# A change to a kernel

A Trainium2 kernel in raw Bass. Each change is traced through the code before it is run; then its result is given, and at the end why.

## The kernel

This version passes the check below. Parts that the changes do not touch are left out, as marked.

~~~python
import math
from contextlib import ExitStack
import concourse.bass as bass
from concourse import mybir
F32 = mybir.dt.float32
BF16 = mybir.dt.bfloat16
U32 = mybir.dt.uint32
ALU = mybir.AluOpType
ACT = mybir.ActivationFunctionType
AX = mybir.AxisListType
P = 128
LAMBDA_INIT = 0.8 - 0.6 * math.exp(-0.3 * (2 - 1))
# ... lines 13 to 17 left out
class Chain:
    def __init__(self, eng, sem, base=0):
        self.eng, self.sem, self.n, self.base = eng, sem, 0, base
    def link(self, ins):
        self.n += 1
        ins.then_inc(self.sem, 1)
        self.eng.wait_ge(self.sem, self.base + self.n)
def from_(t, lo):
    return not isinstance(t, int) or t >= lo
def over_pairs(eng, lo, hi, body, width=2):
    for s in range(lo, hi):
        body(s, s % width)
def layer_norm(nc, tag, X, XN, XNT, ident, NT, x_loaded=None, on_pool=None, on_pe=None, on_sync=None,
               tp=None, on_dve=None):
    with ExitStack() as ctx:
# ... lines 33 to 39 left out
        dve_step = nc.alloc_semaphore(f"{tag}_dve_step")
        var_ready = nc.alloc_semaphore(f"{tag}_var_ready")
        sd_ready = nc.alloc_semaphore(f"{tag}_sd_ready")
        xn_ready = nc.alloc_semaphore(f"{tag}_xn_ready")
        tp_ready = nc.alloc_semaphore(f"{tag}_tp_ready")
        tp_free = nc.alloc_semaphore(f"{tag}_tp_free")
        block = ctx.enter_context(nc.Block())
        if on_pool is not None:
            @block.gpsimd
            def _(pool):
                on_pool()
        if on_sync is not None:
            @block.sync
            def _(sp):
                on_sync(sp)
        @block.vector
        def _(dve):
            chain = Chain(dve, dve_step)
            if on_dve is not None:
                on_dve()
            for t in range(NT):
                if x_loaded is not None and t % 4 == 0:
                    dve.wait_ge(x_loaded[t // 4], 16)
                last = nc.vector.bn_stats(stats[:, t, :], X[:, t, :])
            chain.link(last)
            for t in range(NT):
                last = nc.vector.bn_aggr(mv[:, t, :], stats[:, t, :])
            chain.link(last)
            nc.vector.tensor_scalar_add(ve[:], mv[:, :, 1], LN_EPS).then_inc(var_ready, 1)
            dve.wait_ge(sd_ready, 1)
            chain.link(nc.vector.reciprocal(rstd[:], sd[:]))
            for t in range(NT):
                nc.vector.tensor_scalar(XN[:, t, :], X[:, t, :], mv[:, t, 0:1], rstd[:, t:t + 1],
                                        ALU.subtract, ALU.mult).then_inc(xn_ready, 1)
        @block.scalar
        def _(act):
            act.wait_ge(var_ready, 1)
            nc.scalar.activation(sd[:], ve[:], ACT.Sqrt).then_inc(sd_ready, 1)
            for q in range(NT // 4):
                act.wait_ge(tp_ready, q + 1)
                nc.scalar.activation(XNT[:, q * 512:(q + 1) * 512], tp[:, q % 2, :], ACT.Copy).then_inc(tp_free, 1)
        @block.tensor
        def _(pe):
            for t in range(NT):
                q = t // 4
                if t % 4 == 0 and q >= 2:
                    pe.wait_ge(tp_free, q - 1)
                pe.wait_ge(xn_ready, t + 1)
                last = nc.tensor.transpose(tp[:, q % 2, (t % 4) * P:(t % 4 + 1) * P], XN[:, t, :], ident[:])
                if t % 4 == 3:
                    last.then_inc(tp_ready, 1)
                if on_pe is not None and t % 4 == 3 and q:
                    pe.wait_ge(tp_free, q)
                    for j in range(4 * q - 4, 4 * q):
                        on_pe(j)
            if on_pe is not None:
                pe.wait_ge(tp_free, NT // 4)
                for j in range(NT - 4, NT):
                    on_pe(j)
def diff_attention(nc, X, W3, ident, identb, io, scratch, load_next):
    NB, NTOK, D, H, HS = 2, 1024, 128, 16, 8
    NT = NB * NTOK // P
# ... lines 102 to 111 left out
    with ExitStack() as ctx:
        def sb(name, shape, dt=F32):
            return ctx.enter_context(nc.sbuf_tensor(name, shape, dt))
        def sem(name):
            return nc.alloc_semaphore(name)
# ... lines 117 to 122 left out
        turned_over = nc.alloc_semaphore("a_turned_over")
        QS, KS = (W3[:, i * half:(i + 1) * half].bitcast(BF16).rearrange("p (s h n) -> p s h n", s=NQ, h=2)
                  for i in range(2))
        g_loaded = [nc.alloc_semaphore(f"g_loaded{i}") for i in range(NQ)]
        parts_stored = [nc.alloc_semaphore(f"a_parts_stored{b}") for b in range(NB)]
# ... lines 128 to 138 left out
        with ExitStack() as c2:
# ... lines 140 to 142 left out
            w_turned = nc.alloc_semaphore("a_w_turned")
# ... lines 144 to 148 left out
            w_loaded = nc.alloc_semaphore("a_w_loaded")
            x_loaded = [nc.alloc_semaphore(f"a_x_loaded{i}") for i in range(4)]
# ... lines 151 to 156 left out
            with ExitStack() as c3:
                XN = c3.enter_context(nc.sbuf_tensor("a_XN", [P, NT, D], F32))
                vpad = nc.alloc_semaphore("a_vpad")
                rows_set = nc.alloc_semaphore("a_rows_set")
                mask_zero = nc.alloc_semaphore("a_mask_zero")
                def load_inputs(sp):
                    xv = io["x"].rearrange("b (t p) d -> p (b t) d", p=P)
                    for c in range(4):
                        sp.dma_start(X[:, 4 * c:4 * c + 4, :], xv[:, 4 * c:4 * c + 4, :]).then_inc(x_loaded[c], 16)
# ... lines 166 to 170 left out
                def fill_rows():
                    nc.gpsimd.memset(maskb[:], 0.0).then_inc(mask_zero, 1)
                    nc.gpsimd.wait_ge(mask_zero, 1)
                    nc.gpsimd.affine_select(out=maskb[:], in_=maskb[:], compare_op=ALU.is_ge, fill=NEG, base=0,
                                            pattern=[[0, 4], [-1, P]], channel_multiplier=1).then_inc(rows_set, 1)
# ... lines 176 to 182 left out
            def s2(name):
                return nc.alloc_semaphore(name)
# ... lines 185 to 189 left out
            with nc.Block() as block:
                @block.tensor
                def _(pe):
                    pe.wait_ge(w_loaded, 16 * 9)
                    pe.wait_ge(w_turned, 1)
                    for n, (att, qk, b, c) in enumerate(items):
                        if n >= 3:
                            pe.wait_ge(rest_ready, n - 2)
                        nc.tensor.matmul(pp[:, n % 3, :], WP[:, 2 * att + qk, :],
                                         XNT[:, b * NTOK + c * 512:b * NTOK + c * 512 + 512],
                                         start=True, stop=True).then_inc(qk_ready, 1)
                        t = n
                        if t >= 2:
                            pe.wait_ge(v_free, t - 1)
                        nc.tensor.matmul(pv[:, t % 2, 0:2 * P], XNT[:, t * P:(t + 1) * P], WV[:],
                                         start=True, stop=True).then_inc(v_ready, 1)
                @block.scalar
                def _(act):
                    act.wait_ge(lsum_ready, 1)
                    nc.scalar.activation(le[:], ls[:], ACT.Exp).then_inc(lexp_ready, 1)
                    for n in range(len(items) + 1):
                        if n < len(items):
                            act.wait_ge(qk_ready, n + 1)
                            nc.scalar.activation(part_of(n, 0), pp[:, n % 3, :], ACT.Copy).then_inc(p0_ready, 1)
                        if n:
                            act.wait_ge(rest_ready, n)
                            nc.scalar.activation(part_of(n - 1, 1), rest[:, (n - 1) % 3, :], ACT.Copy)\
                              .then_inc(p1_ready, 1)
                @block.vector
                def _(dve):
# ... lines 220 to 225 left out
                    nc.vector.reduce_sum(ls[:], lp[:], AX.X).then_inc(lsum_ready, 1)
# ... lines 227 to 229 left out
                    for n in range(len(items)):
# ... lines 231 to 233 left out
                        nc.vector.tensor_tensor(rest[:, n % 3, :], pp[:, n % 3, :], part_of(n, 0),
                                                ALU.subtract).then_inc(rest_ready, 1)
# ... lines 236 to 244 left out
                def _(pool):
                    for n in range(len(items)):
                        pool.wait_ge(p1_ready, n + 1)
                        nc.gpsimd.tensor_tensor(part_of(n, 2), rest[:, n % 3, :], part_of(n, 1),
                                                ALU.subtract).then_inc(p2_ready, 1)
                @block.sync
                def _(sp):
                    sp.wait_ge(rows_set, 1)
                    for dst, src in ((identx, identb), (maskx, maskb)):
                        for base in HALF:
                            sp.dma_start(dst[64 - base:128 - base], src[base:base + 64]).then_inc(turned_over, 16)
                    for n, (att, qk, b, c) in enumerate(items):
                        if c == 0:
                            continue
                        sp.wait_ge(p2_ready, n + 1)
                        for part in range(3):
                            dst = QK[qk, part, :, b * 8:(b + 1) * 8, :, att, :]
                            sp.dma_start(dst.rearrange("d g h n -> d (g h) n"), parts[:, n // 2, part])\
                              .then_inc(parts_stored[b], 16)
                        if n == len(items) // 2 + 3:
                            sp.wait_ge(parts_stored[0], NSTORED)
                            load_operands(sp, 0, 0)
        with ExitStack() as c2:
            def s2(name):
                return nc.alloc_semaphore(name)
# ... lines 270 to 324 left out
            with nc.Block() as block:
                @block.sync
                def _(sp):
                    sp.wait_ge(const_s, 1)
                    def m_store(g):
                        sp.wait_ge(s1_free, slot_of["turn", g, 0] + 1)
                        for a, base in enumerate(HALF):
                            for t in range(2):
                                sp.dma_start(QS[base + KR + t:base + KR + t + 1, g % NQ]
                                             .rearrange("o h (k q) -> o (h k) q", q=P),
                                             mrow[2 * KB * a:2 * KB * (a + 1), t]).then_inc(m_rows, 16)
                    load_operands(sp, 1, 1)
                    load_operands(sp, 2, 2)
                    sp.wait_ge(parts_stored[1], NSTORED)
                    m_store(0)
                    for g in range(1, G):
                        m_store(g)
                        if g + 2 < G:
                            sp.wait_ge(s2_done, g * N2 * U)
                            load_operands(sp, g + 2, (g + 2) % NQ)
# ... lines 345 to 448 left out
                def _(act):
                    for b in range(NB):
                        act.wait_ge(parts_stored[b], NSTORED)
                    def sums_out(g, c):
                        act.wait_ge(pv_done, g * N2 + (N2 if c else END0 + 1))
                        nc.scalar.activation(OT[:, g, c * 512:(c + 1) * 512], PV[:], ACT.Copy).then_inc(pv_free, 1)
                    for n in range(G * N2):
                        g, i = divmod(n, N2)
                        for u in range(U):
                            j = n * U + u
                            act.wait_ge(s2_done, j + 1)
                            if n >= 4 and u == 0:
                                act.wait_ge(pv_done, n - 3 + (1 if (n - 4) % N2 == 2 else 0))
                            nc.scalar.activation(PB[:, j % NPB, :], S2[:, j % 3, :], ACT.Exp, scale=SC).then_inc(exp_done, 1)
                        if i == END0 + VALUE_LAG:
                            sums_out(g, 0)
                        if i == VALUE_LAG - 1 and g:
                            sums_out(g - 1, 1)
                    sums_out(G - 1, 1)
                @block.gpsimd
                def _(pool):
                    for g in range(G):
                        for i, k in masked:
                            n = g * N2 + i
                            pool.wait_ge(exp_done, (n + 1) * U)
                            first, col = n * U % NPB, t2[i][k][3]
                            tri = PB[:, first:first + U, col:col + P]
                            nc.gpsimd.affine_select(out=tri, in_=tri, compare_op=ALU.is_ge, fill=0.0, base=0,
                                                    pattern=[[0, U], [1, P]], channel_multiplier=-1).then_inc(mask_done, 1)
# ... lines 478 to 522 left out
        with ExitStack() as c2:
            def sb2(name, shape, dt=F32):
                return c2.enter_context(nc.sbuf_tensor(name, shape, dt))
            def s2(name):
                return nc.alloc_semaphore(name)
# ... lines 528 to 543 left out
            with nc.Block() as block:
                @block.sync
                def _(sp):
                    sp.dma_start(WC[:], io["Wc"].rearrange("(k p) n -> p k n", p=P)).then_inc(wc_loaded, 16)
                    load_next(sp)
# ... lines 549 to 582 left out
                def _(act):
                    for k in range(NP + 4):
                        _, p1, p2, _, p4, _ = stages(k)
                        if p2 is not None:
                            act.wait_ge(var_ready, p2 + 1)
                            nc.scalar.activation(sd[:, p2 % NB2], var[:, p2 % NB2], ACT.Sqrt).then_inc(sd_ready, 1)
                        if p4 is not None:
                            act.wait_ge(yt_done, p4 + 1)
                            nc.scalar.activation(ynT[:], YT[:], ACT.Copy).then_inc(ynt_ready, 1)
                        if p1 is not None:
                            act.wait_ge(yc_ready, p1 + 1)
                            nc.scalar.activation(sq[:, p1 % NB2], yc[:, p1 % NB2], ACT.Square).then_inc(sq_ready, 1)
                @block.gpsimd
                def _(pool):
                    def over_values(ap):
                        return ap.unsqueeze(3).to_broadcast([P, 16, 2, 16])
                    for k in range(NP + 3):
# ... lines 600 to 612 left out
                        if p0 is not None:
                            b = p0 % NB2
                            pool.wait_ge(tp_free, 2 * p0 + 2)
                            nc.gpsimd.tensor_tensor(y1[:, b], y1[:, b], y2[:, b], ALU.subtract).then_inc(y_ready, 1)
                @block.vector
                def _(dve):
                    chain = Chain(dve, c_step)
                    lam_b = lam[:].rearrange("p (k h) -> p k h", h=2)
                    def divide(pr):
                        for t in range(2):
# ... lines 623 to 625 left out
                            chain.link(nc.vector.tensor_tensor(rd[:, q, :, 1], rd[:, q, :, 1], lam_b, ALU.mult))
                            for a, y in ((0, y1), (1, y2)):
                                last = nc.vector.tensor_tensor(
                                    y[:, b, q], TP[:, q, :, a, 0:16],
                                    rd[:, q, :, a].unsqueeze(3).to_broadcast([P, 8, 2, 16]), ALU.mult)
                            last.then_inc(tp_free, 1)
                    for k in range(NP + 5):
                        p0, p1, p2, p3, _, p5 = stages(k)
                        if p3 is not None:
# ... lines 635 to 637 left out
                            nc.vector.tensor_scalar(rs[:, b], rs[:, b], 1.0 - LAMBDA_INIT, None, ALU.mult)\
                              .then_inc(rs_ready, 1)
                        if p2 is not None:
                            b = p2 % NB2
                            dve.wait_ge(sq_ready, p2 + 1)
                            chain.link(nc.vector.reduce_sum(var[:, b], sq[:, b], AX.X))
                            nc.vector.tensor_scalar(var[:, b], var[:, b], 1.0 / 16, LN_EPS, ALU.mult, ALU.add)\
                              .then_inc(var_ready, 1)
                        if p1 is not None:
                            b = p1 % NB2
                            dve.wait_ge(y_ready, p1 + 1)
                            chain.link(nc.vector.reduce_sum(mean[:, b], y1[:, b], AX.X))
                            nc.vector.tensor_scalar(mean[:, b], mean[:, b], 1.0 / 16, None, ALU.mult)\
                              .then_inc(mean_ready, 1)
                        if p0 is not None:
                            divide(p0)
                        if p5 is not None:
                            dve.wait_ge(oc_done, p5 + 1)
                            xs = X[:, 2 * p5:2 * p5 + 2, :].rearrange("p t d -> p (t d)")
                            nc.vector.tensor_tensor(xs, xs, OC[:, 0:2 * P], ALU.add).then_inc(x_added, 1)
class Router:
    E, TOPK, FF = 8, 2, 512
    NT = 16
    SLOTS = NT * TOPK + E - 1
def load_experts(nc, sp, W3, io, loaded):
    E, FF = Router.E, Router.FF
# ... lines 664 to 669 left out
def moe(nc, tag, X, W3, ident, io, scratch, experts_loaded, prefetch, store=None):
    E, FF, NT, SLOTS = Router.E, Router.FF, Router.NT, Router.SLOTS
    FK = FF // P
    NTOK, ROWS = NT * P, 2 * NT * P
    XD, YD = scratch["xn"], scratch["yd"]
# ... lines 675 to 677 left out
    with ExitStack() as ctx:
        def sb(name, shape, dt=F32):
            return ctx.enter_context(nc.sbuf_tensor(f"{tag}_{name}", shape, dt))
        def sem(name):
            return nc.alloc_semaphore(f"{tag}_{name}")
        wts = sb("wts", [P, 2, NT])
        source = sb("source", [P, SLOTS], U32)
        target = sb("target", [P, SLOTS], U32)
        etab = sb("etab", [1, SLOTS], U32)
        with ExitStack() as c2:
            def sb2(name, shape, dt=F32):
                return c2.enter_context(nc.sbuf_tensor(f"{tag}_{name}", shape, dt))
            def s2(name):
                return nc.alloc_semaphore(f"{tag}_{name}")
# ... lines 692 to 698 left out
            ios = sb2("ios", [1, SLOTS])
# ... lines 700 to 709 left out
            sover = sb2("sover", [1, SLOTS, E])
            sef = sb2("sef", [1, SLOTS])
            iol = sb2("iol", [P, P], BF16)
            iop = sb2("iop", [P, 1])
            spare = sb2("spare", [P, SLOTS])
            pair = sb2("pair", [P, 2 * NT])
            iosl = sb2("iosl", [P, SLOTS])
            slot_oh = sb2("slot_oh", [P, 2 * NT, SLOTS])
            place_oh = sb2("place_oh", [P, 2 * NT, P], BF16)
# ... lines 719 to 725 stand in the diff
            rw_loaded, const_r, r_step, lg_done, z_ready, ex_ready, m_ready, rc_done, xn_stored, slotted, marked, placed, iv_done = map(
                s2, ("rw_loaded", "const_r", "r_step", "lg_done", "z_ready", "ex_ready", "m_ready", "rc_done", "xn_stored",
                     "slotted", "marked", "placed", "iv_done"))
            def constants():
                nc.gpsimd.iota(ioe[:], [[1, E]], base=0, channel_multiplier=0,
                               allow_small_or_imprecise_dtypes=True).then_inc(const_r, 1)
                nc.gpsimd.iota(iot[:], [[P, NT]], base=0, channel_multiplier=0,
                               allow_small_or_imprecise_dtypes=True).then_inc(const_r, 1)
                nc.gpsimd.iota(ios[:], [[1, SLOTS]], base=0, channel_multiplier=0,
                               allow_small_or_imprecise_dtypes=True).then_inc(const_r, 1)
                nc.gpsimd.iota(iosl[:], [[1, SLOTS]], base=0, channel_multiplier=0,
                               allow_small_or_imprecise_dtypes=True).then_inc(const_r, 1)
                nc.gpsimd.iota(iol[:], [[1, P]], base=0, channel_multiplier=0,
# ... lines 739 to 745 stand in the diff
                nc.gpsimd.memset(ones[:], 1.0).then_inc(const_r, 1)
                nc.gpsimd.memset(tri[:], 1.0).then_inc(const_r, 1)
                nc.gpsimd.wait_ge(const_r, 10)
                nc.gpsimd.affine_select(out=tri[:], in_=tri[:], compare_op=ALU.is_gt, fill=0.0, base=0,
                                        pattern=[[1, P]], channel_multiplier=-1).then_inc(const_r, 1)
            def load_router(sp):
                with nc.allow_non_contiguous_dma("router weights, 4 KiB"):
                    sp.dma_start(RW[:], io["router_w"].rearrange("e d -> d e")).then_inc(rw_loaded, 16)
# ... lines 754 to 760 left out
            layer_norm(nc, tag + "_ln", X, XN, XNT, ident, NT, None, constants, logits, load_router)
            with nc.Block() as block:
                @block.sync
                def _(sp):
                    sp.dma_start(XD[:, :].rearrange("(t p) d -> p t d", p=P), XN[:]).then_inc(xn_stored, 16)
                    sp.wait_ge(xn_stored, 16)
                @block.tensor
                def _(pe):
                    pe.wait_ge(const_r, 11)
                    pe.wait_ge(m_ready, 1)
                    Mf = M[:].rearrange("p t e -> p (t e)")
                    nc.tensor.matmul(RC[:, 0].rearrange("p t e -> p (t e)"), tri[:], Mf, start=True, stop=True)
                    nc.tensor.matmul(RC[:, 1].rearrange("p t e -> p (t e)"), ones[:], Mf, start=True, stop=True)\
                      .then_inc(rc_done, 1)
                    pe.wait_ge(marked, 2)
                    for i in range(2 * NT):
                        if i % 8 == 0:
                            pe.wait_ge(placed, i // 8 + 1)
                        last = nc.tensor.matmul(IV[:, 0:2 * SLOTS], place_oh[:, i], marks[:, i].rearrange("p a s -> p (a s)"),
                                                start=(i == 0), stop=(i == 2 * NT - 1))
                    last.then_inc(iv_done, 1)
                @block.scalar
                def _(act):
                    act.wait_ge(z_ready, 1)
                    nc.scalar.activation(ex[:], z[:], ACT.Exp).then_inc(ex_ready, 1)
                    act.wait_ge(slotted, 1)
                    nc.scalar.activation(marks[:, :, 1], slot_oh[:], ACT.Copy, scale=iop[:, 0:1]).then_inc(marked, 1)
                @block.vector
                def _(dve):
# ... lines 790 to 794 left out
                    chain.link(nc.vector.reduce_max(lmax[:], lg, AX.X))
                    nc.vector.tensor_tensor(z[:], lg, per_tile(lmax[:]), ALU.subtract).then_inc(z_ready, 1)
                    dve.wait_ge(ex_ready, 1)
                    chain.link(nc.vector.reduce_sum(lsum[:], ex[:], AX.X))
                    chain.link(nc.vector.reciprocal(lrec[:], lsum[:]))
                    chain.link(nc.vector.tensor_tensor(prob[:], ex[:], per_tile(lrec[:]), ALU.mult))
# ... lines 801 to 805 left out
                    nc.vector.tensor_tensor(wsum[:], top[:, :, 0], top[:, :, 1], ALU.add)
# ... lines 807 to 809 left out
                    for k in range(2):
                        nc.vector.tensor_tensor(wts[:, k], top[:, :, k], wrec[:], ALU.mult)
                    dve.wait_ge(const_r, 11)
                    for k in range(2):
                        last = nc.vector.tensor_tensor(OH[:, k], ioe[:].unsqueeze(1).to_broadcast([P, NT, E]),
                                                       per_tile(tidf[:, k]), ALU.is_equal)
                    chain.link(last)
                    nc.vector.tensor_tensor(M[:], OH[:, 0], OH[:, 1], ALU.add).then_inc(m_ready, 1)
                    dve.wait_ge(rc_done, 1)
                    chain.link(nc.vector.tensor_copy(cnt[:], RC[:, 1]))
                    for e in range(E):
                        last = nc.vector.tensor_tensor_scan(out=cinc[:, :, e], data0=ones[:, 0:NT], data1=cnt[:, :, e],
                                                            initial=0.0, op0=ALU.mult, op1=ALU.add)
# ... lines 823 to 825 left out
                    chain.link(nc.vector.reduce_sum(tiles[:], over[:], AX.X))
                    chain.link(nc.vector.tensor_tensor_scan(out=ends[:], data0=ones[:, 0:E], data1=tiles[:], initial=0.0,
                                                            op0=ALU.mult, op1=ALU.add))
                    chain.link(nc.vector.tensor_tensor(base[:], ends[:], tiles[:], ALU.subtract))
                    chain.link(nc.vector.tensor_scalar(base[:], base[:], float(P), None, ALU.mult))
                    chain.link(nc.vector.tensor_tensor(pos[:], cinc[:], cnt[:], ALU.subtract))
                    chain.link(nc.vector.tensor_tensor(pos[:], pos[:], RC[:, 0], ALU.add))
                    chain.link(nc.vector.tensor_tensor(pos[:], pos[:], base[:].unsqueeze(1).to_broadcast([P, NT, E]), ALU.add))
                    for k in range(2):
                        last = nc.vector.tensor_tensor(sel[:, k], pos[:], OH[:, k], ALU.mult)
                    chain.link(last)
                    chain.link(nc.vector.reduce_sum(posf[:], sel[:], AX.X))
# ... lines 838 to 842 left out
                    nc.vector.tensor_tensor(slot_oh[:], iosl[:].unsqueeze(1).to_broadcast([P, 2 * NT, SLOTS]),
                                            slotf[:].unsqueeze(2).to_broadcast([P, 2 * NT, SLOTS]), ALU.is_equal)\
                      .then_inc(slotted, 1)
                    dve.wait_ge(slotted, 1)
                    nc.vector.tensor_tensor(marks[:, :, 0], slot_oh[:], pair[:].unsqueeze(2)
                                            .to_broadcast([P, 2 * NT, SLOTS]), ALU.mult).then_inc(marked, 1)
                    for i in range(2 * NT):
                        ins = nc.vector.tensor_scalar(place_oh[:, i], iol[:], place[:, i:i + 1], None, ALU.is_equal)
                        if i % 8 == 7:
                            ins.then_inc(placed, 1)
                    chain.link(nc.vector.tensor_tensor(sover[:], ios[:].unsqueeze(2).to_broadcast([1, SLOTS, E]),
                                                       ends[0:1, :].unsqueeze(1).to_broadcast([1, SLOTS, E]), ALU.is_ge))
                    chain.link(nc.vector.reduce_sum(sef[:], sover[:], AX.X))
# ... lines 856 to 871 stand in the diff
            def sb2(name, shape, dt=F32):
                return c2.enter_context(nc.sbuf_tensor(f"{tag}_{name}", shape, dt))
            def s2(name):
                return nc.alloc_semaphore(f"{tag}_{name}")
            xs = sb2("xs", [P, XB, P])
            xt = sb2("xt", [P, 2, P])
# ... lines 878 to 883 stand in the diff
            UP = c2.enter_context(nc.psum_tensor(f"{tag}_UP", [P, 2, FF], F32))
            YP = c2.enter_context(nc.psum_tensor(f"{tag}_YP", [P, 512], F32))
            xs_loaded = [s2(f"xs_loaded{i}") for i in range(XB)]
# ... lines 887 to 893 stand in the diff
                        if s >= XB:
                            pool.wait_ge(xt_done, s - XB + 1)
                        pool.indirect_dma_start(out=xs[:, s % XB], out_offset=None, in_=XD[:, :],
                                                in_offset=bass.IndirectOffsetOnAxis(ap=source[:, s:s + 1], axis=0))\
                            .then_inc(xs_loaded[s % XB], 16)
                    def scatter(s):
                        pool.wait_ge(y_copied, s + 1)
                        pool.indirect_dma_start(out=YD[:, :], out_offset=bass.IndirectOffsetOnAxis(
                            ap=target[:, s:s + 1], axis=0), in_=ys[:, s % 2], in_offset=None)\
                            .then_inc(ys_stored[s % 2], 16)
                    for s in range(XB):
                        gather(s)
                    for s in range(SLOTS):
# ... lines 907 to 914 stand in the diff
                        pe.wait_ge(xs_loaded[s % XB], s // XB * 16 + 16)
                        if s:
                            pe.wait_ge(xt_copied, s)
                        nc.tensor.transpose(XT[:, 0:P], xs[:, s % XB], ident[:]).then_inc(xt_done, 1)
                    def expert(s):
                        return pe.value_load(etab[0:1, s:s + 1], min_val=0, max_val=E - 1)
                    def up(s):
                        pe.wait_ge(w_copied, s + 1)
# ... lines 923 to 941 left out
                    for s in range(SLOTS):
                        e = expert(s)
                        if s + 1 < SLOTS:
                            up(s + 1)
                        if s + 2 < SLOTS:
# ... lines 947 to 949 left out
                def _(act):
                    def x_copy(s, b):
                        act.wait_ge(xt_done, s + 1)
                        nc.scalar.activation(xt[:, b], XT[:, 0:P], ACT.Copy).then_inc(xt_copied, 1)
# ... lines 954 to 956 left out
                    def w_copy(s):
# ... lines 958 to 960 left out
                        nc.scalar.activation(wgu[:, s % 2], W3[:, 0:2 * n].rearrange("p (k e f) -> p k e f", k=2, e=E)
                                             [:, :, bass.ds(e, 1), :].rearrange("p k o f -> p k (o f)"), ACT.Copy)\
                          .then_inc(w_copied, 1)
                    act.wait_ge(experts_loaded, 48)
                    w_copy(0)
                    x_copy(0, 0)
                    w_copy(1)
                    for s in range(SLOTS):
                        if s + 1 < SLOTS:
                            x_copy(s + 1, (s + 1) % 2)
# ... lines 971 to 976 stand in the diff
                        dve.wait_ge(silu_done, s + 1)
                        dve.wait_ge(u_done, s + 1)
                        nc.vector.tensor_tensor(hs[:, b], gs[:, b], UP[:, b], ALU.mult).then_inc(h_ready, 1)
                    def y_copy(s, b):
                        dve.wait_ge(y_done, s + 1)
                        if not isinstance(s, int) or s >= 2:
                            dve.wait_ge(ys_stored[b], (s - b) * 8)
                        nc.vector.tensor_copy(ys[:, b], YP[:, 0:P]).then_inc(y_copied, 1)
                    for s in range(SLOTS):
                        gate(s, s % 2)
# ... lines 987 to 1030 stand in the diff
    VW = DH + 1
    EPS, SHIFT = 1e-6, 2.0
    with ExitStack() as ctx:
        def sb(name, shape, dt=F32):
            return ctx.enter_context(nc.sbuf_tensor("d_" + name, shape, dt))
        def sem(name):
            return nc.alloc_semaphore("d_" + name)
        XNT = sb("XNT", [P, NT * P])
# ... lines 1039 to 1068 left out
        def psum(name, shape):
            return ctx.enter_context(nc.psum_tensor("d_" + name, shape, F32))
# ... lines 1071 to 1077 left out
        (xc_ready, proj_done, elu_done, v_done, exp_done, yt_done, yt_copied, kt_done,
         kt_copied, lb_done, at_done, expd_done, neg_done, w_done, inter_done, intra_done,
         ox_ready, comb_done, rd_step, rd_ready, yn_done, wo_done, x_added, su_done, ks_done,
         sd_done, supd_done, masked) = map(sem, names)
        ZP, LP, TP = LB[:].rearrange("p h n -> p (h n)"), OI, OX
        LTP = (AT[0:3 * H].rearrange("p h n -> p (h n)"), SU[0:3 * H, :])
        (const_d, z_done, step_d, mz_ready, ez_ready, ez1_ready, lz_ready, la_ready, l_done, rem_ready, l_ready, e_ready,
         lp_ready, lt_done, lt_copied, nl_ready, nlc_ready, cut_ready) = map(
# ... lines 1086 to 1088 left out
        def constants():
# ... lines 1090 to 1093 left out
            nc.gpsimd.affine_select(out=triu[:], in_=triu[:], compare_op=ALU.is_ge, fill=0.0, base=0,
                                    pattern=[[1, P]], channel_multiplier=-1).then_inc(const_d, 1)
            for part in range(3):
                if part:
                    nc.gpsimd.wait_ge(const_d, 4 + part)
                nc.gpsimd.affine_select(out=pick1[:], in_=pick1[:], compare_op=ALU.not_equal, fill=1.0,
                                        base=-H * part, pattern=[[-1, H]],
                                        channel_multiplier=1).then_inc(const_d, 1)
# ... lines 1102 to 1114 left out
        layer_norm(nc, "d_ln", X, XN, XNT, ident, NT, None, constants, decay_logits, None, PA)
        with nc.Block() as block:
# ... lines 1117 to 1283 left out
            def _(act):
                def exp_(n, k, j):
# ... lines 1286 to 1288 left out
                    nc.scalar.activation(enegs[:, k], PA[:, j % 2], ACT.Relu, scale=-1.0).then_inc(neg_done, 1)
                    act.wait_ge(neg_done, n * 4 + (k + 1))
                    nc.scalar.activation(etmp[:, k], enegs[:, k], ACT.Exp, scale=-1.0).then_inc(exp_done, 1)
                def v_copy(n, b, c):
# ... lines 1293 to 1296 left out
                    nc.scalar.activation(V1[:, b, 8 * c:8 * c + 8, 0:DH], PA[:, c].rearrange("p (h v) -> p h v", v=DH),
                                         ACT.Copy).then_inc(v_done, 1)
# ... lines 1299 to 1306 left out
                def yt_copy(t, c):
# ... lines 1308 to 1310 left out
                    nc.scalar.activation(YTS[:, 4 * c:4 * c + 4], TR[:], ACT.Copy).then_inc(yt_copied, 1)
# ... lines 1312 to 1372 left out
            def _(pool):
# ... lines 1374 to 1380 left out
                def mask(t, i):
                    pool.wait_ge(expd_done, t * 4 + (i + 1))
                    nc.gpsimd.tensor_tensor(gate_d[:, i:i + 1], ident[:, 0:1], ident[:, 0:1], ALU.add)
                    nc.gpsimd.affine_select(out=DM[:, i % 2], in_=DM[:, i % 2], compare_op=ALU.is_ge, fill=0.0, base=0,
                                            pattern=[[0, 4], [1, P]], channel_multiplier=-1).then_inc(masked, 1)
                def keys_decayed(t, b):
# ... lines 1387 to 1389 left out
                    nc.gpsimd.tensor_tensor(KS[:, b].rearrange("p (h v) -> p h v", v=DH),
                                            Kn[:, b].rearrange("p (h v) -> p h v", v=DH),
                                            wk[:, bass.ds(t, 1), :].rearrange("p o h -> p (o h)").unsqueeze(2)
                                            .to_broadcast([P, H, DH]), ALU.mult).then_inc(ks_done, 1)
                def state_decayed(t, c):
# ... lines 1395 to 1397 left out
                    nc.gpsimd.tensor_tensor(SD[:, q].rearrange("p k h v -> p k (h v)"),
                                            S[:, q].rearrange("p k h v -> p k (h v)"),
                                            dec[:, bass.ds(t, 1), q].rearrange("p o h -> p (o h)").unsqueeze(2)
                                            .to_broadcast([P, 4, 2 * VW]), ALU.mult).then_inc(sd_done, 1)
                def divide(t, b):
# ... lines 1403 to 1405 left out
                    nc.gpsimd.tensor_tensor(YN[:].rearrange("p (h v) -> p h v", v=DH), O[:, b, :, 0:DH],
                                            rd[:].unsqueeze(2).to_broadcast([P, H, DH]), ALU.mult).then_inc(yn_done, 1)
# ... lines 1408 to 1439 left out
            def _(dve):
                def elu(n, k, j, dst):
                    dve.wait_ge(exp_done, n * 4 + (k + 1))
                    nc.vector.scalar_tensor_tensor(out=dst, in0=PA[:, j % 2], scalar=0.0, in1=etmp[:, k], op0=ALU.max,
                                                   op1=ALU.add).then_inc(elu_done, 1)
# ... lines 1445 to 1455 left out
                def weigh(t, i):
# ... lines 1457 to 1460 left out
                    nc.vector.tensor_tensor(WB[:, i % 2], AT[:], DM[:, i % 2], ALU.mult).then_inc(w_done, 1)
                def combine(t, b, i):
# ... lines 1463 to 1465 left out
                    nc.vector.tensor_tensor(ox[:], OX[:, 0:4 * VW].rearrange("p (h v) -> p h v", v=VW),
                                            eL[:, bass.ds(t, 1), 4 * i:4 * i + 4].rearrange("p o h -> p (o h)")
                                            .unsqueeze(2).to_broadcast([P, 4, VW]), ALU.mult).then_inc(ox_ready, 1)
                    dve.wait_ge(ox_ready, t * 4 + (i + 1))
                    nc.vector.tensor_tensor(O[:, b, 4 * i:4 * i + 4].rearrange("p h v -> p (h v)"), OI[:, 0:4 * VW],
                                            ox[:].rearrange("p h v -> p (h v)"), ALU.add).then_inc(comb_done, 1)
# ... lines 1472 to 1488 left out
                def add_out(t):
                    dve.wait_ge(wo_done, t + 1)
                    xs = X[:, bass.ds(t, 1), :].rearrange("p o d -> p (o d)")
                    nc.vector.tensor_tensor(xs, xs, SU[:, 0:D], ALU.add).then_inc(x_added, 1)
# ... lines 1493 to 1523 left out
                nc.vector.scalar_tensor_tensor(out=la[:], in0=zz[:], scalar=0.0, in1=lz[:], op0=ALU.min,
                                               op1=ALU.subtract).then_inc(la_ready, 1)
# ... lines 1526 to 1528 left out
                nc.vector.tensor_tensor(rem[:].rearrange("p t h -> p (t h)"), TP[:, 0:NT * H],
                                        L[:].rearrange("p t h -> p (t h)"), ALU.subtract).then_inc(rem_ready, 1)
# ... lines 1531 to 1535 left out
                nc.vector.tensor_tensor(Lp[:, :, 2], Lr[:], Lp[:, :, 1], ALU.subtract).then_inc(lp_ready, 1)
# ... lines 1537 to 1548 left out
def program(nc, io, out, upto="all"):
    NT = 16
    with ExitStack() as ctx:
        X = ctx.enter_context(nc.sbuf_tensor("X", [P, NT, P], F32))
# ... lines 1553 to 1558 left out
        scratch = {"qk": nc.dram_tensor("qk_parts", [2, 3, 8, 16, 2, 2, 1024], BF16, kind="Internal"),
                   "xn": nc.dram_tensor("xn_rows", [NT * P, P], F32, kind="Internal"),
                   "yd": nc.dram_tensor("yd_rows", [2 * NT * P + Router.SLOTS * P, P], F32, kind="Internal")}
        with nc.Block() as block:
            @block.gpsimd
            def _(pool):
                nc.gpsimd.memset(ident[:], 0.0).then_inc(ident_zero, 1)
                nc.gpsimd.memset(identb[:], 0.0).then_inc(ident_zero, 1)
                pool.wait_ge(ident_zero, 2)
                for m in (ident, identb):
                    nc.gpsimd.affine_select(out=m[:], in_=m[:], compare_op=ALU.not_equal, fill=1.0, base=0,
                                            pattern=[[-1, P]], channel_multiplier=1).then_inc(ident_zero, 1)
# ... lines 1571 to 1602 left out
            def _(sp):
                sp.wait_ge(out_stored, 16 * 4)
# ... lines 1605 to 1622 left out
~~~

## The check

Each version is built for the chip and then run in the instruction-level simulator with its race detector on. The run must end, and the outputs must be finite and agree with the reference within bounds. A version can fail by a data race, a semaphore race, a deadlock, NaN or inf, wrong values, a read of memory that it has not written, or a refusal by the build. The simulator fills memory that was never written with NaN and refuses most reads of bytes that still belong to an earlier tile. The race detector takes semaphore waits and drains, with what follows from them, as order. Queue order serves between TensorE's matmuls and transposes, except in the row-tile case below; on another engine it does not order a compute instruction's write after an earlier compute instruction's read, whatever the distance. It also counts as data races, when nothing orders them, two engines on one PSUM bank and 32-partition quadrant, reads included; two matmuls from different row tiles of one tiling mode into one bank and quadrant; and two Pool instructions in which different Q7 cores both read or both write the same 16 partitions, the cores being counted from each operand's start partition. A wait on an engine's compute instruction covers its earlier compute instructions. Most reads of SBUF or PSUM bytes last written under another tensor's name are refused, padding included.

## Change 1, to the kernel above

~~~diff
--- before.py
+++ after.py
@@ -719,7 +719,8 @@
             marks = sb2("marks", [P, 2 * NT, 2, SLOTS], BF16)
             posi, sloti, placei = (sb2(k, [P, 2 * NT], U32) for k in ("posi", "sloti", "placei"))
             slotf, place = (sb2(k, [P, 2 * NT]) for k in ("slotf", "place"))
-            A, B, second, empty, token = (sb2(k, [P, SLOTS]) for k in ("A", "B", "second", "empty", "token"))
+            A, B, second, empty, token, tile_no = (
+                sb2(k, [P, SLOTS]) for k in ("A", "B", "second", "empty", "token", "tile_no"))
             IV = c2.enter_context(nc.psum_tensor(f"{tag}_IV", [P, 512], F32))
             LG = c2.enter_context(nc.psum_tensor(f"{tag}_LG", [P, 512], F32))
             RC = c2.enter_context(nc.psum_tensor(f"{tag}_RC", [P, 4, NT, E], F32))
@@ -739,7 +740,7 @@
                                allow_small_or_imprecise_dtypes=True).then_inc(const_r, 1)
                 nc.gpsimd.iota(iop[:], [[0, 1]], base=0, channel_multiplier=1,
                                allow_small_or_imprecise_dtypes=True).then_inc(const_r, 1)
-                nc.gpsimd.iota(spare[:], [[P, SLOTS]], base=ROWS + P, channel_multiplier=1,
+                nc.gpsimd.iota(spare[:], [[P, SLOTS]], base=ROWS + 1, channel_multiplier=1,
                                allow_small_or_imprecise_dtypes=True).then_inc(const_r, 1)
                 nc.gpsimd.iota(pair[:], [[1, 2 * NT]], base=1, channel_multiplier=0,
                                allow_small_or_imprecise_dtypes=True).then_inc(const_r, 1)
@@ -856,16 +857,18 @@
                     nc.vector.tensor_scalar(etab[:], sef[:], float(E - 1), None, ALU.min)
                     dve.wait_ge(iv_done, 1)
                     nc.vector.tensor_copy(A[:], IV[:, 0:SLOTS])
-                    chain.link(nc.vector.tensor_scalar_add(B[:], IV[:, SLOTS:2 * SLOTS], -float(P)))
-                    nc.vector.tensor_scalar(second[:], A[:], float(NT + 1), -float(NT), ALU.is_ge, ALU.mult)
-                    chain.link(nc.vector.scalar_tensor_tensor(out=empty[:], in0=A[:], scalar=0.0, in1=spare[:], op0=ALU.is_equal,
-                                                              op1=ALU.mult))
-                    chain.link(nc.vector.tensor_tensor(second[:], second[:], A[:], ALU.add))
-                    nc.vector.scalar_tensor_tensor(out=token[:], in0=second[:], scalar=float(P), in1=B[:], op0=ALU.mult,
+                    chain.link(nc.vector.tensor_scalar(B[:], IV[:, SLOTS:2 * SLOTS], float(P), None, ALU.subtract))
+                    chain.link(nc.vector.tensor_scalar(second[:], A[:], float(NT + 1), -float(NT), ALU.is_ge, ALU.mult))
+                    chain.link(nc.vector.tensor_tensor(tile_no[:], second[:], A[:], ALU.add))
+                    nc.vector.scalar_tensor_tensor(out=token[:], in0=tile_no[:], scalar=float(P), in1=B[:], op0=ALU.mult,
                                                    op1=ALU.add)
-                    chain.link(nc.vector.scalar_tensor_tensor(out=B[:], in0=A[:], scalar=float(P), in1=B[:], op0=ALU.mult,
-                                                              op1=ALU.add))
+                    chain.link(nc.vector.scalar_tensor_tensor(out=empty[:], in0=A[:], scalar=0.0, in1=spare[:],
+                                                              op0=ALU.is_equal, op1=ALU.mult))
                     nc.vector.tensor_scalar(source[:], token[:], 0.0, None, ALU.max)
+                    chain.link(nc.vector.tensor_scalar(B[:], IV[:, SLOTS:2 * SLOTS], float(NT), -1.0, ALU.mult, ALU.add))
+                    chain.link(nc.vector.scalar_tensor_tensor(out=B[:], in0=second[:], scalar=-float(NTOK // NT), in1=B[:],
+                                                              op0=ALU.mult, op1=ALU.add))
+                    chain.link(nc.vector.tensor_tensor(B[:], B[:], tile_no[:], ALU.add))
                     nc.vector.tensor_tensor(target[:], B[:], empty[:], ALU.add)
         XB = 4
         with ExitStack() as c2:
@@ -878,6 +881,9 @@
             gs = sb2("gs", [P, 2, FF])
             hs = sb2("hs", [P, 2, FF])
             ys = sb2("ys", [P, 2, P])
+            GB = sb2("GB", [P, 4, 2, 4, P])
+            gathered = [[s2(f"gathered{q}{k}") for k in range(2)] for q in range(4)]
+            weighted, first_added, summed, last_summed = map(s2, ("weighted", "first_added", "summed", "last_summed"))
             wgu = sb2("wgu", [P, 2, 2, FF])
             XT = c2.enter_context(nc.psum_tensor(f"{tag}_XT", [P, 512], F32))
             GP = c2.enter_context(nc.psum_tensor(f"{tag}_GP", [P, 2, FF], F32))
@@ -887,7 +893,23 @@
             ys_stored = [s2(f"ys_stored{i}") for i in range(2)]
             w_copied, xt_done, xt_copied, g_done, u_done, silu_done, h_ready, y_done, y_copied = map(
                 s2, ("w_copied", "xt_done", "xt_copied", "g_done", "u_done", "silu_done", "h_ready", "y_done", "y_copied"))
+            def results_in(eng, k):
+                eng.wait_ge(ys_stored[0], 16 * ((SLOTS + 1) // 2))
+                eng.wait_ge(ys_stored[1], 16 * (SLOTS // 2))
+                rows = YD[k * NTOK:(k + 1) * NTOK, :].rearrange("(p t) d -> p t d", t=NT)
+                for q in range(4):
+                    eng.dma_start(GB[:, q, k], rows[:, 4 * q:4 * q + 4, :]).then_inc(gathered[q][k], 16)
             with nc.Block() as block:
+                @block.sync
+                def _(sp):
+                    results_in(sp, 0)
+                    if store is not None:
+                        for q in range(4):
+                            if q < 3:
+                                sp.wait_ge(summed, q + 1)
+                            else:
+                                sp.wait_ge(last_summed, 1)
+                            store(sp, q)
                 @block.gpsimd
                 def _(pool):
                     def gather(s):
@@ -907,8 +929,11 @@
                         if s + XB < SLOTS:
                             gather(s + XB)
                         scatter(s)
-                    pool.wait_ge(ys_stored[0], 16 * ((SLOTS + 1) // 2))
-                    pool.wait_ge(ys_stored[1], 16 * (SLOTS // 2))
+                    for q in range(3):
+                        pool.wait_ge(weighted, 4 * q + 4)
+                        pool.wait_ge(first_added, q + 1)
+                        nc.gpsimd.tensor_tensor(X[:, 4 * q:4 * q + 4, :], X[:, 4 * q:4 * q + 4, :], GB[:, q, 1], ALU.add)\
+                          .then_inc(summed, 1)
                 @block.tensor
                 def _(pe):
                     def x_turn(s):
@@ -971,6 +996,13 @@
                         silu(s, s % 2)
                         if s + 2 < SLOTS:
                             w_copy(s + 2)
+                    results_in(act, 1)
+                    for t in range(NT):
+                        q = t // 4
+                        if t % 4 == 0:
+                            act.wait_ge(gathered[q][1], 16)
+                        nc.scalar.activation(GB[:, q, 1, t % 4], GB[:, q, 1, t % 4], ACT.Copy, scale=wts[:, 1, t:t + 1])\
+                          .then_inc(weighted, 1)
                 @block.vector
                 def _(dve):
                     def gate(s, b):
@@ -987,44 +1019,19 @@
                         if s:
                             y_copy(s - 1, (s - 1) % 2)
                     y_copy(SLOTS - 1, (SLOTS - 1) % 2)
-        with ExitStack() as c2:
-            GB = c2.enter_context(nc.sbuf_tensor(f"{tag}_GB", [P, NT, 2, P], F32))
-            gathered = [nc.alloc_semaphore(f"{tag}_gathered{i}") for i in range(4)]
-            weighted = nc.alloc_semaphore(f"{tag}_weighted")
-            summed = nc.alloc_semaphore(f"{tag}_summed")
-            added = nc.alloc_semaphore(f"{tag}_added")
-            with nc.Block() as block:
-                @block.sync
-                def _(sp):
-                    for q in range(4):
-                        for k in range(2):
-                            rows = slice(k * NTOK + q * 4 * P, k * NTOK + (q + 1) * 4 * P)
-                            sp.dma_start(GB[:, 4 * q:4 * q + 4, k], YD[rows, :].rearrange("(t p) d -> p t d", p=P))\
-                              .then_inc(gathered[q], 16)
-                    if store is not None:
-                        for q in range(4):
-                            sp.wait_ge(summed, 4 * q + 4)
-                            store(sp, q)
-                @block.scalar
-                def _(act):
                     for t in range(NT):
+                        q = t // 4
                         if t % 4 == 0:
-                            act.wait_ge(gathered[t // 4], 16 * 2)
-                        nc.scalar.activation(GB[:, t, 0, :], GB[:, t, 0, :], ACT.Copy, scale=wts[:, 0, t:t + 1])\
-                          .then_inc(weighted, 1)
-                @block.gpsimd
-                def _(pool):
-                    for q in range(4):
-                        pool.wait_ge(weighted, 4 * q + 4)
-                        nc.gpsimd.tensor_tensor(X[:, 4 * q:4 * q + 4, :], X[:, 4 * q:4 * q + 4, :],
-                                                GB[:, 4 * q:4 * q + 4, 0, :], ALU.add).then_inc(added, 1)
-                @block.vector
-                def _(dve):
-                    for t in range(NT):
-                        if t % 4 == 0:
-                            dve.wait_ge(added, t // 4 + 1)
-                        nc.vector.scalar_tensor_tensor(out=X[:, t, :], in0=GB[:, t, 1, :], scalar=wts[:, 1, t:t + 1],
-                                                       in1=X[:, t, :], op0=ALU.mult, op1=ALU.add).then_inc(summed, 1)
+                            dve.wait_ge(gathered[q][0], 16)
+                        last = nc.vector.scalar_tensor_tensor(out=X[:, t, :], in0=GB[:, q, 0, t % 4],
+                                                              scalar=wts[:, 0, t:t + 1], in1=X[:, t, :], op0=ALU.mult,
+                                                              op1=ALU.add)
+                        if t % 4 == 3:
+                            last.then_inc(first_added, 1)
+                    dve.wait_ge(weighted, NT)
+                    dve.wait_ge(first_added, 4)
+                    nc.vector.tensor_tensor(X[:, 12:16, :], X[:, 12:16, :], GB[:, 3, 1], ALU.add)\
+                      .then_inc(last_summed, 1)
 def decay_attention(nc, X, ident, identb, weights):
     NT, CPS, D, H, DH = 16, 8, 128, 16, 64
     HP, HG = H // 2, 4
~~~

### Trace

1. Hunks in diff order.
 (a) New `tile_no` [P, SLOTS] fp32, 156 bytes per partition.
 (b) `spare` iota base goes from ROWS + P to ROWS + 1.
 (c) The index arithmetic on the vector engine is rewritten: A, B, second, tile_no, empty, token, source, target.
 (d) The second scope gains GB [P, 4, 2, 4, P], eight `gathered` semaphores, `weighted`, `first_added`, `summed` and `last_summed`.
 (e) `results_in` is added, along with a sync program that loads half 0 and stores.
 (f) The Pool tail drops its two `ys_stored` waits and adds three sums.
 (g) The scalar tail loads half 1 and scales it.
 (h) The vector tail adds half 0 and the last group's half 1; the old third block is removed.

2. Index values. `iop` has base 0 and multiplier 1, so the second half of `marks` carries p; `pair` has base 1, so A = k*16 + t + 1 for a filled slot entry. For k=0, t=0, p=5: A=1, B=5-128=-123, second=0, tile_no=1, token=128-123=5, so source=5. That matches the unchanged `XD[:, :].rearrange("(t p) d -> p t d", p=P)`. For k=1, t=15, p=127: A=32, second=-16, tile_no=16, token=2048-1=2047, the last token. The source side is unchanged in value.

3. Target. B becomes IV*16 - 1, then adds `-float(NTOK // NT)` = -128 times second, then tile_no. For k=0, t=0, p=5: 80-1+0+1=80 = p*16+t. For k=1, t=15, p=127: 2032-1+2048+16=4095 = 2048+127*16+15. The reader uses `rows = YD[k * NTOK:(k + 1) * NTOK, :].rearrange("(p t) d -> p t d", t=NT)`, so partition p, tile t is row k*2048 + p*16 + t. Writer and reader agree.

4. Do empty entries land in bounds and away from real rows? A=0 and IV=0 give B=-1, second=0, tile_no=0. `empty` is spare = 4096+1+128s+p, so target = 4096+128s+p. The last, s=38, p=127, is 9087; YD has 4096+39*128=9088 rows. In bounds and unique. Their source is max(-128, 0)=0, a valid row. All values are small integers, exact in fp32.

5. Hazards inside that sequence. Is `B` overwritten while `token` still reads it? `token` carries no link, but the next instruction, `empty`, does, and a wait on an engine's compute instruction covers its earlier compute instructions; the new write of B follows that wait. The same link covers `token` for `source`. A is covered by the link on B, `second` and `tile_no` are linked, and each step of B is linked before `target`. IV is read after `iv_done`, and no other printed access in that block touches its bank afterwards. Each instruction has at most one PSUM input.

6. Space. GB takes 4*2*4*128*4 = 16 KiB. It now stands beside xs 2, xt 1, gs 4, hs 4, ys 1 and wgu 8 KiB, about 36 KiB with GB. X adds 8 KiB and the three expert weight sets 48 KiB. This is far below about 208 KiB usable. PSUM is unchanged in this scope.

7. Semaphore supply. Each call trades seven old names (four gathered, weighted, summed, added) for twelve, a growth of five. The Trainium skill gives 256 per core. The left-out allocations prevent an exact total, so this remains a small open risk, not a finding.

8. Do the loads wait for every scatter? Slots 0, 2, ..., 38 are 20 scatters on `ys_stored[0]`: 320 = 16*((39+1)//2). Odd slots are 19: 304. `results_in` waits on both, once on sync and once on scalar. Full counts mean landed data by the Trainium skill's DMA page. Two scatters on one semaphore do not overlap: `y_copy` of s waits for (s-b)*8, which is 16 at s=2, before it allows scatter s. Every one of the 4096 real rows is named by one pair, so the loads read written DRAM.

9. Deadlock? The scalar engine calls `results_in(act, 1)` only after its slot loop, and the vector tail begins after the last `y_copy`. Pool issues all scatters before its first `weighted` wait. No scatter depends on a new semaphore, so no cycle runs through the scatters. Scalar can issue plain DMAs through hardware descriptor generation.

10. GB accesses. `gathered[q][k]` has one DMA each, so 16 is unambiguous. Scalar waits on `gathered[q][1]` at t=0, 4, 8, 12 and scales `GB[:, q, 1, t % 4]` in place, each slice once. In its loop over t the vector engine waits on `gathered[q][0]` and reads only half 0. The halves are disjoint. `wts` was written in the earlier block, in the outer scope, and survives.

11. X, first trip. The vector engine updates X[:, 0..3] and increments `first_added` on t=3, covering t=0..2. Pool waits for weighted 4 and first_added 1, then adds GB[:, 0, 1]. Meanwhile the vector engine is at X[:, 4..], which is disjoint. Middle trip, q=2: weighted 12, first_added 3, tiles 8..11. Pool operands are in SBUF only and start at partition 0.

12. X, last group: Pool stops at q=2. The vector engine waits for weighted 16 and first_added 4, which orders its own read after write of tiles 12..15 as well as the scalar writes. `last_summed` then rises to 1. Sync stores q=0..2 after `summed` 1, 2, 3, and q=3 after `last_summed`. One engine increments each counter, so no wait can be met by mixed increments.

13. Removed waits. Pool's final `ys_stored` waits protected YD, ys and target at the block's end; sync and scalar now make the same waits before that end. All GB loads are awaited by scalar or vector. The new memory is written by DMA after the block that used any older tenant. The next call's scatters follow those consumed loads.

14. No fault follows. The riskiest new access is the strided reading of YD under the new row order, closed by the B arithmetic in step 3 and by `eng.wait_ge(ys_stored[0], 16 * ((SLOTS + 1) // 2))` with its odd partner. The forecast is a pass, with the semaphore total the residual doubt.

Verdict before the run: it passes the check (chance of passing: 87 in 100).

### Result

The version passed the check.

## Why change 1 passed

A near version failed with a semaphore race:

~~~text
SemaphoreRace: DVE (I-21609) increments semaphore 134:m2_summed from 3 to 4 and is not ordered after SP (I-18074)'s wait for it >= 1, which can be met by Pool (I-18393) (incremented it to 1) and also by this update: on hardware the wait may pass after either.
~~~

From that version to this one:

~~~diff
--- before.py
+++ after.py
@@ -722,5 +722,4 @@
             A, B, second, empty, token, tile_no = (
                 sb2(k, [P, SLOTS]) for k in ("A", "B", "second", "empty", "token", "tile_no"))
-            sourced = s2("sourced")
             IV = c2.enter_context(nc.psum_tensor(f"{tag}_IV", [P, 512], F32))
             LG = c2.enter_context(nc.psum_tensor(f"{tag}_LG", [P, 512], F32))
@@ -866,5 +865,5 @@
                     chain.link(nc.vector.scalar_tensor_tensor(out=empty[:], in0=A[:], scalar=0.0, in1=spare[:],
                                                               op0=ALU.is_equal, op1=ALU.mult))
-                    nc.vector.tensor_scalar(source[:], token[:], 0.0, None, ALU.max).then_inc(sourced, 1)
+                    nc.vector.tensor_scalar(source[:], token[:], 0.0, None, ALU.max)
                     chain.link(nc.vector.tensor_scalar(B[:], IV[:, SLOTS:2 * SLOTS], float(NT), -1.0, ALU.mult, ALU.add))
                     chain.link(nc.vector.scalar_tensor_tensor(out=B[:], in0=second[:], scalar=-float(NTOK // NT), in1=B[:],
@@ -885,5 +884,5 @@
             GB = sb2("GB", [P, 4, 2, 4, P])
             gathered = [[s2(f"gathered{q}{k}") for k in range(2)] for q in range(4)]
-            weighted, first_added, summed = s2("weighted"), s2("first_added"), s2("summed")
+            weighted, first_added, summed, last_summed = map(s2, ("weighted", "first_added", "summed", "last_summed"))
             wgu = sb2("wgu", [P, 2, 2, FF])
             XT = c2.enter_context(nc.psum_tensor(f"{tag}_XT", [P, 512], F32))
@@ -907,5 +906,8 @@
                     if store is not None:
                         for q in range(4):
-                            sp.wait_ge(summed, q + 1)
+                            if q < 3:
+                                sp.wait_ge(summed, q + 1)
+                            else:
+                                sp.wait_ge(last_summed, 1)
                             store(sp, q)
                 @block.gpsimd
@@ -1029,5 +1031,6 @@
                     dve.wait_ge(weighted, NT)
                     dve.wait_ge(first_added, 4)
-                    nc.vector.tensor_tensor(X[:, 12:16, :], X[:, 12:16, :], GB[:, 3, 1], ALU.add).then_inc(summed, 1)
+                    nc.vector.tensor_tensor(X[:, 12:16, :], X[:, 12:16, :], GB[:, 3, 1], ALU.add)\
+                      .then_inc(last_summed, 1)
 def decay_attention(nc, X, ident, identb, weights):
     NT, CPS, D, H, DH = 16, 8, 128, 16, 64
~~~

The easiest place to break was the last group. Pool sums groups 0 to 2 and raises `summed`; the vector engine sums tiles 12 to 15. Its add waits only on `dve.wait_ge(weighted, NT)` and `dve.wait_ge(first_added, 4)`, raised by the scalar engine and the vector engine itself, so nothing orders it after Pool's three sums or after SP's waits on them.

In this version that add ends in `.then_inc(last_summed, 1)`, and SP uses `sp.wait_ge(last_summed, 1)` for q=3. Thus `summed` has Pool as its only incrementer, and value q+1 means that groups 0 to q are summed.

In the near version the same add incremented `summed`. The message names the pair: DVE's increment "from 3 to 4" is not ordered after SP's wait for >= 1, which Pool's or DVE's update can meet. If DVE came first, `store(sp, 0)` could start before Pool's first sum; that order was not run. The rule, a wait that different unordered increments can meet, comes from the check and the message.

The row order also holds: target p*16+t, plus 2048 for k=1, matches `"(p t) d -> p t d"`.

On a chip. No chip run of this version is shown, and a pass in the simulator leaves that open.

The trace in hindsight. Step 12 decided it: "One engine increments each counter" is what separates this version from the near one (apart from the dropped `sourced` increment, which no printed line waits on), with `summed` at 1, 2, 3 from Pool and `last_summed` at 1 from the vector engine. Step 14 named the row order as the riskiest access instead; that was sound, recounted as 80, 4095 and 9087 of 9088 rows, but it is not where the near version broke. Step 7 rested on left-out allocations; the pass settles that the five extra semaphores per call fit the build. Step 6 rested partly on left-out shapes for W3, and the pass settles that space suffices.

To carry over. When work raising one counting semaphore is split between two engines, check whether either engine's increment can arrive before the other's; if nothing orders them, a wait for a low count does not say which part is done.
